# A change to a kernel

A Trainium2 kernel in raw Bass. Each change is traced through the code before it is run; then its result is given, and at the end why.

## The inputs

From the reference program:

~~~python
kernel_name = 'mk_flamingo_gated_d2_seqx_r4_65f1d5'
~~~

The reference program's inputs, by name, type and shape:

~~~text
x: float32 [16, 256, 256]
ctx_2048: float32 [16, 256, 512]
mask_BxS2_if0: int32 [16, 256]
g_xattn: float32 [2]
g_ffn: float32 [2]
L0_xattn_Wq: float32 [256, 1024]
L0_xattn_Wkv: float32 [512, 2048]
L0_xattn_null_kv: float32 [2, 64]
L0_xattn_Wout: float32 [1024, 256]
L0_xattn_ln_scale: float32 [256]
L0_xattn_ln_bias: float32 [256]
L0_ffn_w1: float32 [1024, 256]
L0_ffn_b1: float32 [1024]
L0_ffn_w2: float32 [256, 1024]
L0_ffn_b2: float32 [256]
L1_xattn_W_in: float32 [256, 256]
L1_xattn_b_in: float32 [256]
L1_xattn_g_res: float32 [256]
L1_xattn_g_init: float32 [512]
L1_ffn_router_scale: float32 [256]
L1_ffn_router_w: float32 [256, 8]
L1_ffn_gating_w: float32 [8, 2, 512, 256]
L1_ffn_linear_w: float32 [8, 512, 256]
L1_ffn_per_expert_scale: float32 [8]
~~~

## The kernel

This version passes the check below. Parts that the changes do not touch are left out, as marked.

~~~python
import numpy as np
import concourse.bass as bass
from concourse import mybir
from contextlib import ExitStack
FP32 = mybir.dt.float32
FP16 = mybir.dt.float16
FP8 = mybir.dt.float8e4
I32 = mybir.dt.int32
U32 = mybir.dt.uint32
ALU = mybir.AluOpType
ACT = mybir.ActivationFunctionType
AX = mybir.AxisListType
P = 128
NB, NTOK, D = 16, 256, 256
CTX = 512
HEADS, DH = 16, 64
INNER = HEADS * DH
HID0 = 4 * D
E, HID, TOPK = 8, 512, 2
TT = NTOK // P
KD, KC, KF, KH0 = D // P, CTX // P, INNER // P, HID0 // P
PAIRS = HEADS // 2
NTOKENS = NB * NTOK
WS = 64.0
SM = DH ** -0.5
LOGP = np.float32(-0.001)
DT = float(-np.log(-np.expm1(LOGP)))
BCOEF = float(np.exp(LOGP))
EXPERT_ROWS = NTOKENS
N_TILES = NTOKENS * TOPK // P + E
TABLE_COLS = ((E - 1) * EXPERT_ROWS + N_TILES * P + P - 1) // P
# ... lines 32 to 46 stand in the diff
    def __init__(self, half, par):
        self.half, self.par = half, par
# ... lines 49 to 53 left out
class WorkBanks:
# ... lines 55 to 57 left out
        self.full = [list(c) for c in self.count]
# ... lines 59 to 61 left out
    def units(self, parts, base):
        at, local, pos = {}, [[0] * NWORK, [0] * NWORK], 0
        for name, halved, part in UNITS:
# ... lines 65 to 83 left out
        self.full = self.count
# ... lines 85 to 87 left out
        self.base = self.count if isinstance(step, int) else self.full + (step - 1) * self.per
# ... lines 89 to 97 left out
def at_least(eng, sem, value):
    if not (isinstance(value, int) and value <= 0):
        eng.wait_ge(sem, value)
# ... lines 101 to 103 left out
    one = view[bass.ds(n, 1)]
    return one.rearrange("o p a b -> (o p) a b") if len(one.shape) == 4 else one.rearrange("o p a -> (o p) a")
def pick1(i):
    return slice(i, i + 1) if isinstance(i, int) else bass.ds(i, 1)
VECTOR_STEPS = 55
POOL_STEPS = 19
def build(nc, x, ctx, lens, g_xattn, g_ffn, Wq, Wkv, null_kv, Wout, ln_scale, ln_bias, w1, b1, w2, b2,
          W_in, b_in, g_res, g_init, router_scale, router_w, gating_w, linear_w, expert_scale, out):
    es = ExitStack()
    with es:
        phase = [es]
        def sb(name, shape, dt=FP32):
# ... lines 116 to 130 left out
        before = sb("before", [P, P], FP16)
# ... lines 132 to 152 left out
        Wqh, Wql = sb("Wqh", [P, KD, INNER], FP16), sb("Wql", [P, KD, INNER], FP16)
        Wkh, Wkl = sb("Wkh", [P, KC, 2 * INNER], FP16), sb("Wkl", [P, KC, 2 * INNER], FP16)
        Woh, Wol = sb("Woh", [P, KF, D], FP16), sb("Wol", [P, KF, D], FP16)
        W1h, W1l = sb("W1h", [P, KD, HID0], FP16), sb("W1l", [P, KD, HID0], FP16)
# ... lines 157 to 161 left out
        b1c = sb("b1c", [P, KH0])
# ... lines 163 to 167 left out
        bidx = sb("bidx", [P, 2, NB])
        cx = [sb(f"cx{i}", [P, TT, CTX]) for i in range(2)]
# ... lines 170 to 195 left out
        xn = sb("xn", [P, TT, D])
        xTh, xTl = sb("xTh", [P, KD, NTOK], FP16), sb("xTl", [P, KD, NTOK], FP16)
        cTh, cTl = sb("cTh", [P, KC, NTOK], FP16), sb("cTl", [P, KC, NTOK], FP16)
        qh = [sb(f"qh{i}", [P, KF, NTOK], FP16) for i in range(2)]
        ql = [sb(f"ql{i}", [P, KF, NTOK], FP16) for i in range(2)]
        kh = [sb(f"kh{i}", [P, KF, NTOK], FP16) for i in range(2)]
        kl = [sb(f"kl{i}", [P, KF, NTOK], FP16) for i in range(2)]
        vh = [sb(f"vh{i}", [P, TT, INNER], FP16) for i in range(2)]
        vl = [sb(f"vl{i}", [P, TT, INNER], FP16) for i in range(2)]
# ... lines 205 to 209 left out
        prob = sb("prob", [P, 2, TT, NTOK])
        mx = sb("mx", [P, 2, TT])
        nm = sb("nm", [P, 2, TT])
        rs = sb("rs", [P, 2, TT])
        d0 = sb("d0", [P, 2, TT])
        p0 = sb("p0", [P, 2, TT])
# ... lines 216 to 218 left out
        p0T = sb("p0T", [HEADS, NTOK])
        pTh, pTl = sb("pTh", [P, 2, 2, NTOK], FP16), sb("pTl", [P, 2, 2, NTOK], FP16)
# ... lines 221 to 223 left out
        x1Th, x1Tl = sb("x1Th", [P, KD, NTOK], FP16), sb("x1Tl", [P, KD, NTOK], FP16)
        hq = sb("hq", [P, KH0, NTOK], FP8)
        x2 = sb("x2", [P, TT, D])
        xh = sb("xh", [P, TT, D])
        xhTh, xhTl = sb("xhTh", [P, KD, NTOK], FP16), sb("xhTl", [P, KD, NTOK], FP16)
        onehot = sb("onehot", [P, 2, NTOK], FP16)
        bnd = sb("bnd", [P, NTOK])
        bcur = sb("bcur", [P, 2, 1])
        bcur2 = sb("bcur2", [P, 2])
        cum = sb("cum", [P, NTOK])
        arg = sb("arg", [P, 2, NTOK])
        dec = sb("dec", [P, 2, NTOK])
        x3 = sb("x3", [P, TT, D])
        x4 = sb("x4", [P, TT, D])
        x4T = sb("x4T", [P, KD, NTOK])
        st = {n: sb("st_" + n, [P, TT, 6]) for n in ("ln1", "lno", "ln2", "ln3", "ln4")}
        mv = {n: sb("mv_" + n, [P, TT, 2]) for n in st}
        rstd = {n: sb("rstd_" + n, [P, TT]) for n in st}
# ... lines 242 to 257 left out
        dl = sb("dl", [P, TT, 1])
        wk = sb("wk", [P, TT, TOPK])
# ... lines 260 to 263 left out
        gsp = sb("gsp", [P, 2, KD, HID], FP16)
# ... lines 265 to 280 left out
        S = [pb("S0"), pb("S1")]
        T = [pb("T0"), pb("T1")]
        O = pb("O")
        W = [pb(f"W{i}") for i in range(NWORK)]
# ... lines 285 to 301 left out
        full = [sem(f"work_full{k}") for k in range(NWORK)]
        half = [sem(f"work_high{k}") for k in range(NWORK)]
        free = [sem(f"work_free{k}") for k in range(NWORK)]
# ... lines 305 to 309 left out
        s_nrm = {n: sem("norm_" + n) for n in ("ln1", "ln2", "ln3", "ln4")}
        s_sim = [sem("scores0"), sem("scores1")]
        s_max = [sem("max0"), sem("max1")]
        s_exp = [sem("exp0"), sem("exp1")]
        s_d0 = sem("null_arg")
        s_p0 = sem("null_exp")
        s_prob = sem("prob_normed")
        s_pT = [sem("probT0"), sem("probT1")]
        s_pTh = [sem("probT_high0"), sem("probT_high1")]
        s_pTl = [sem("probT_low0"), sem("probT_low1")]
        s_pv = sem("attn_out")
        s_oh = sem("attn_high")
        s_ol = sem("attn_low")
# ... lines 323 to 330 left out
        s_argm = sem("decay_arg")
        s_dec = sem("decay_exp")
# ... lines 333 to 335 left out
        s_dl = sem("logit_gap")
        s_e1 = sem("second_exp")
        s_rec = sem("records_ready")
        s_scat = [sem(f"records_out{i}") for i in range(TT * TOPK)]
        s_x3o, s_x4o = sem("x3_out"), sem("x4_out")
        s_lsp = sem("linear_split")
        s_go, s_lo = sem("gating_out"), sem("linear_out")
        s_bcur = sem("boundaries_picked")
# ... lines 344 to 347 left out
        s_xp, s_xgh, s_xgl = sem("rows_T"), sem("rows_T_high"), sem("rows_T_low")
# ... lines 349 to 401 left out
        def wait_apart(eng, sem, value):
            if isinstance(value, int):
                at_least(eng, sem, value)
            else:
                value = eng.compute_val(value)
                eng.wait_ge(s_init, 1)
                eng.wait_ge(sem, value)
# ... lines 409 to 492 left out
            def link(ins):
                made[0] += 1
                ins.then_inc(s_made, 1)
                pool.wait_ge(s_made, made[0])
# ... lines 497 to 527 left out
                def link(ins):
                    n = own.add()
                    ins.then_inc(s_pool, 1)
                    wait_apart(pool, s_pool, n)
# ... lines 532 to 610 left out
        def _(act):
            A = nc.scalar.activation
# ... lines 613 to 617 left out
            def natural_out(dst, unit, scale=1.0, **form):
                act.wait_ge(s_upe, unit)
                A(dst, banks_of[unit][:, :], ACT.Copy, scale=scale, **form).then_inc(s_uact, 1)
# ... lines 621 to 636 left out
            act.wait_ge(s_init, 1)
            work = WorkBanks()
# ... lines 639 to 648 stand in the diff
                    A(dst, W[k][:, :], ACT.Copy, scale=scale).then_inc(half[k], 1)
# ... lines 650 to 736 stand in the diff
                act.wait_ge(s_scat[c], 16 * NB)
            def table_in(i, r):
                at = act.value_load(row0[0:1, pick1(i)], min_val=0, max_val=TABLE_ROWS - P)
                act.dma_start(trow[r][:, :], table_d[bass.ds(at, P), :]).then_inc(s_tab[r], 16)
            def x_high(i, r):
                act.wait_ge(s_xp, i + 1)
                A(xgh[r % 2][:, :, :].rearrange("p a b -> p (a b)"), XP[:, 0:D], ACT.Copy).then_inc(s_xgh, 1)
            def tile(i, quarter, r, front, back):
# ... lines 745 to 748 left out
                if back:
                    act.wait_ge(s_ap, i)
                    at_least(act, s_lin, i - 1)
                    A(aH[:, :], AP_[:, :], ACT.Copy).then_inc(s_ah, 1)
                if front:
                    act.wait_ge(s_g0, i + 1)
                    at_least(act, s_act, i)
                    A(gel[:, :], G0[:, :], ACT.Gelu_apprx_tanh, scale=1 / WS).then_inc(s_gel, 1)
# ... lines 757 to 763 left out
        def _(pe):
# ... lines 765 to 769 left out
            def tr(o, src, n=P):
                return nc.tensor.transpose(o, src, ident[0:n, 0:n])
# ... lines 772 to 782 left out
            def w2_unit(unit, m):
                for c in range(4):
                    ins = tr(banks_of[unit][:, c * P:(c + 1) * P],
                             w2s[:, c % 2, (2 * m + c // 2) * P:(2 * m + c // 2 + 1) * P])
                ins.then_inc(s_upe, 1)
# ... lines 788 to 811 left out
            def step(i, parts):
                work.begin(i.n, parts)
                nxt, post = i.shift(1), i.shift(-1)
                N_, B_ = nxt.par, i.par
                def bank(name, m=0):
                    k, nfull, _ = work.at[name][m]
                    at_least(pe, free[k], nfull - 1)
                    return W[k], full[k]
                def evicted(name, m=0):
                    k, nfull, _ = work.at[name][m]
                    pe.wait_ge(free[k], nfull)
# ... lines 823 to 835 left out
                def prob_T(j):
                    pe.wait_ge(s_prob, i.n * 8 + j + 1)
                    for h in range(2):
                        at_least(pe, s_pTl[h], i.n * 8 + j)
                        for t in range(TT):
                            for kt in range(2):
                                ins = tr(T[h][:, kt * NTOK + t * P:kt * NTOK + (t + 1) * P],
                                         prob[:, h, t, kt * P:(kt + 1) * P])
                        ins.then_inc(s_pT[h], 1)
                def values(j):
                    if j % 2 == 0:
                        at_least(pe, s_ol, i.n * 4 + j // 2)
                    for h in range(2):
                        pe.wait_ge(s_pTl[h], i.n * 8 + j + 1)
# ... lines 850 to 858 left out
                    ins.then_inc(s_pv, 1)
                def p0T_unit():
                    o, s = bank("p0T")
# ... lines 862 to 876 stand in the diff
                    for k in range(KD):
                        for t in range(TT):
                            ins = tr(o[:, k * NTOK + t * P:k * NTOK + (t + 1) * P], src[:, t, k * P:(k + 1) * P])
                    ins.then_inc(s, 1)
                def columns(name, m, wh, wl, kk, xh_, xl_, off=0):
                    o, s = bank(name, m)
                    for f in range(2):
                        c = slice(off + (2 * m + f) * P, off + (2 * m + f + 1) * P)
                        for k in range(kk):
# ... lines 886 to 891 stand in the diff
                    o, s = bank("v", m)
                    tok = slice((m // 2) * P, (m // 2 + 1) * P)
                    c = slice(INNER + (m % 2) * 512, INNER + (m % 2 + 1) * 512)
                    for k in range(KC):
                        ins = mm3(o[:, :], cTh[:, k, tok], cTl[:, k, tok], Wkh[:, k, c], Wkl[:, k, c],
                                  k == 0, k == KC - 1)
                    ins.then_inc(s, 1)
# ... lines 899 to 916 left out
                def w2_unit():
                    for k, nfull, _ in work.at["w1"]:
                        wait_apart(pe, free[k], nfull)
                    k, nfull, _ = work.at["w2"][0]
# ... lines 921 to 927 left out
                def count_unit():
                    pe.wait_ge(s_hot, post.n + 1)
                    o, s = bank("count")
                    M(o[:, 0:NTOK], ones16[:, :], onehot[:, 0, :], start=True, stop=False)
                    M(o[:, 0:NTOK], ones16[:, :], onehot[:, 1, :], start=False, stop=True).then_inc(s, 1)
                def win_unit():
# ... lines 934 to 951 left out
                def logits_unit():
                    evicted("x4T")
                    o, s = bank("logits")
                    for t in range(TT):
                        for k in range(KD):
                            ins = M(o[:, t * E:(t + 1) * E], x4T[:, k, t * P:(t + 1) * P], rw[:, k, :],
                                    start=(k == 0), stop=(k == KD - 1))
                    ins.then_inc(s, 1)
                def rank_unit():
                    pe.wait_ge(s_ms, post.n + 1)
                    o, s = bank("rank")
                    M(o[:, 0:E], before[:, :], msel[:, 0, :], start=True, stop=True)
                    M(o[:, E:2 * E], before[:, :], msel[:, 1, :], start=True, stop=False)
# ... lines 965 to 1040 stand in the diff
                pe.wait_ge(s_xg[r], 16 * (quarter + 1))
                at_least(pe, s_xgl, i)
                for k in range(KD):
# ... lines 1044 to 1085 left out
        def _(dve):
            V = nc.vector
            made = [0]
            def link(ins):
                made[0] += 1
                ins.then_inc(s_madev, 1)
                dve.wait_ge(s_madev, made[0])
# ... lines 1093 to 1115 left out
            def low(n):
                dve.wait_ge(s_high, n + 1)
                V.scalar_tensor_tensor(chunks[n][2], stg[n % 2], WS, chunks[n][1], ALU.mult, ALU.subtract)\
                    .then_inc(s_stage, 1)
# ... lines 1120 to 1148 left out
            work = WorkBanks()
            def step(i, parts):
                own.begin(i.n)
                work.begin(i.n, parts)
                nxt, post = i.shift(1), i.shift(-1)
# ... lines 1154 to 1156 left out
                def link(ins):
                    dve.wait_ge(s_step, done(ins))
                def low(name, m, dst, hi, scale=1.0):
                    k, _, nhalf = work.at[name][m]
                    dve.wait_ge(half[k], nhalf)
                    V.scalar_tensor_tensor(dst, W[k][:, :], scale, hi, ALU.mult, ALU.subtract).then_inc(free[k], 1)
                def flat(ap):
                    return ap.rearrange("p a b -> p (a b)")
# ... lines 1165 to 1171 left out
                def normed(name, b, dst, src, scale):
                    dve.wait_ge(s_rstd[name], b.n + 1)
                    for t in range(TT):
                        ins = V.tensor_scalar(dst[:, t, :], src[t], mv[name][:, t, 0:1], scale[:, t:t + 1],
                                              ALU.subtract, ALU.mult)
                    return ins
                def tiles(buf):
                    return [buf[:, t, :] for t in range(TT)]
                def attn_low(m):
# ... lines 1181 to 1187 stand in the diff
                        V.scalar_tensor_tensor(nm[:, h, :], mx[:, h, :], -SM, ns0[i.par][:, :, 2 * j + h],
                                               ALU.mult, ALU.min).then_inc(s_max[h], 1)
                    for h in range(2):
                        dve.wait_ge(s_max[h], i.n * 8 + j + 1)
# ... lines 1192 to 1197 stand in the diff
                    link(V.tensor_tensor(den[:, :, :], rs[:, :, :], p0[:, :, :], ALU.add))
                    link(V.reciprocal(rden[:, :, :], den[:, :, :]))
                    V.tensor_tensor(p0n[i.par][:, :, 2 * j:2 * j + 2].rearrange("p t h -> p h t"), p0[:, :, :],
# ... lines 1201 to 1205 left out
                def attn_out():
                    k, nfull, _ = work.at["wout"][0]
# ... lines 1208 to 1217 stand in the diff
                    link(ins)
                    dve.wait_ge(s_xb, post.n + 1)
                    link(V.tensor_tensor(x1[:, :, :], x1[:, :, :], xb[:, :, :], ALU.add))
                    stats("ln2", tiles(x1))
                def ffn_out():
                    k, nfull, _ = work.at["w2"][0]
                    dve.wait_ge(full[k], nfull)
                    for t in range(TT):
                        ins = V.tensor_tensor(o16[:, t, :], W[k][:, t * D:(t + 1) * D], bq_b[:, :], ALU.add)
                    ins.then_inc(free[k], 1)
                    dve.wait_ge(free[k], nfull)
# ... lines 1229 to 1231 left out
                def boundaries():
                    k, nfull, _ = work.at["count"][0]
                    dve.wait_ge(full[k], nfull)
                    V.tensor_scalar(bnd[:, :], W[k][:, 0:NTOK], 1.0, None, ALU.min).then_inc(free[k], 1)
                    dve.wait_ge(free[k], nfull)
                    V.tensor_tensor_scan(cum[:, :], bnd[:, :], zrow[:, :], 0.0, ALU.add, ALU.add).then_inc(s_cum, 1)
                def second_attn_out():
                    k, nfull, _ = work.at["win"][0]
                    dve.wait_ge(full[k], nfull)
                    dve.wait_ge(s_x2b, post.n + 1)
                    at_least(dve, s_x3o, 16 * post.n)
                    V.scalar_tensor_tensor(flat(x3[:, :, :]), W[k][:, :], tgs[:, 2:3], flat(xb[:, :, :]),
                                           ALU.mult, ALU.add).then_inc(free[k], 1)
                    dve.wait_ge(free[k], nfull)
                    stats("ln4", tiles(x3))
                def select():
                    k, nfull, _ = work.at["logits"][0]
                    dve.wait_ge(full[k], nfull)
                    for t in range(TT):
                        ins = V.tensor_scalar(lg[:, t, :], W[k][:, t * E:(t + 1) * E], rr["ln4"][:, t:t + 1], None, ALU.mult)
# ... lines 1252 to 1256 left out
                    V.tensor_tensor(dl[:, :, :], mx8[:, :, 1:2], mx8[:, :, 0:1], ALU.subtract).then_inc(s_dl, 1)
# ... lines 1258 to 1265 left out
                def weigh():
# ... lines 1267 to 1269 left out
                    dve.wait_ge(s_e1, post.n + 1)
# ... lines 1271 to 1273 left out
                    for c in range(TT * TOPK):
                        at_least(dve, s_scat[c], 16 * post.n)
                    V.tensor_tensor(rec[:, :, 1].bitcast(FP32), flat(wk[:, :, :]), esc[:, :], ALU.mult)
# ... lines 1277 to 1385 stand in the diff
            def link(ins):
                made_b[0] += 1
                ins.then_inc(s_tiles, 1)
                dve.wait_ge(s_tiles, made_b[0])
# ... lines 1390 to 1449 left out
    for i, (shape, dtype) in enumerate(_OUTS):
# ... lines 1451 to 1456 left out
~~~

## The check

Each version is built for the chip and then run in the instruction-level simulator with its race detector on. The run must end, and the outputs must be finite and agree with the reference within bounds. A version can fail by a data race, a semaphore race, a deadlock, NaN or inf, wrong values, a read of memory that it has not written, or a refusal by the build. The simulator fills memory that was never written with NaN and refuses most reads of bytes that still belong to an earlier tile.

## Change 1, to the kernel above

~~~diff
--- before.py
+++ after.py
@@ -32,15 +32,15 @@
 TABLE_ROWS = TABLE_COLS * P
 ALL_ROWS = NTOKENS + P
 PRE, ATTN, POST = "pre", "attn", "post"
-UNITS = [("p0T", False, POST), ("ctxT", True, PRE), ("ctxT", True, PRE), ("xT", True, PRE), ("wout", False, POST),
-         ("q", True, PRE), ("q", True, PRE), ("q", True, PRE), ("q", True, PRE), ("s0", False, PRE),
-         ("x1T", True, POST), ("k", True, PRE),
+UNITS = [("p0T", False, POST), ("ctxT", True, PRE), ("wout", False, POST), ("ctxT", True, PRE),
+         ("xT", True, PRE), ("k", True, PRE), ("q", True, PRE), ("q", True, PRE),
+         ("k", True, PRE), ("x1T", True, POST), ("q", True, PRE), ("q", True, PRE), ("s0", False, PRE),
          ("w1", False, POST), ("w1", False, POST), ("w1", False, POST), ("w1", False, POST),
          ("k", True, PRE), ("w2", False, POST), ("count", False, POST),
-         ("k", True, PRE), ("k", True, PRE), ("xhT", True, POST),
+         ("k", True, PRE), ("v", True, PRE), ("xhT", True, POST),
          ("v", True, PRE), ("win", False, POST),
-         ("x4T", False, POST), ("v", True, PRE), ("gT", True, ATTN), ("gT", True, ATTN),
-         ("logits", False, POST), ("v", True, PRE), ("v", True, PRE), ("rank", False, POST)]
+         ("v", True, PRE), ("v", True, PRE), ("x4T", False, POST), ("logits", False, POST),
+         ("gT", True, ATTN), ("gT", True, ATTN), ("rank", False, POST)]
 NWORK = 3
 LOOP_STEPS = NB - 4
 class Batch:
@@ -639,10 +639,6 @@
             def step(i, parts):
                 work.begin(i.n, parts)
                 nxt, post = i.shift(1), i.shift(-1)
-                def halved(name, dst, scale=1.0):
-                    for m, (k, nfull, _) in enumerate(work.at[name]):
-                        act.wait_ge(full[k], nfull)
-                        A(dst(m), W[k][:, :], ACT.Copy, scale=scale).then_inc(half[k], 1)
                 def one(name, m, dst, scale=1.0):
                     k, nfull, _ = work.at[name][m]
                     act.wait_ge(full[k], nfull)
@@ -650,87 +646,110 @@
                 def attn_high(m):
                     act.wait_ge(s_pv, i.n * 8 + 2 * m + 2)
                     A(aTh[:, 2 * m:2 * m + 2, :].rearrange("p a b -> p (a b)"), O[:, :], ACT.Copy).then_inc(s_oh, 1)
+                def flat(ap):
+                    return ap.rearrange("p a b -> p (a b)")
+                def prob_high(j):
+                    for h in range(2):
+                        act.wait_ge(s_pT[h], i.n * 8 + j + 1)
+                        at_least(act, s_pv, i.n * 8 + j)
+                        A(flat(pTh[:, h, :, :]), T[h][:, :], ACT.Copy).then_inc(s_pTh[h], 1)
+                def exps(j):
+                    for h in range(2):
+                        act.wait_ge(s_max[h], i.n * 8 + j + 1)
+                        at_least(act, s_pT[h], i.n * 8 + j)
+                        for t in range(TT):
+                            ins = A(prob[:, h, t, :], S[h][:, t * NTOK:(t + 1) * NTOK], ACT.Exp,
+                                    bias=nm[:, h, t:t + 1], scale=SM, accum_out=rs[:, h, t:t + 1])
+                        ins.then_inc(s_exp[h], 1)
+                    act.wait_ge(s_d0, i.n * 8 + j + 1)
+                    A(p0[:, :, :], d0[:, :, :], ACT.Exp).then_inc(s_p0, 1)
+                def whole(name, dst):
+                    k, nfull, _ = work.at[name][0]
+                    act.wait_ge(full[k], nfull)
+                    A(dst, W[k][0:dst.shape[0], 0:dst.shape[1]], ACT.Copy).then_inc(free[k], 1)
+                def q_high(m):
+                    one("q", m, flat(qh[nxt.par][:, 2 * m:2 * m + 2, :]), 1 / WS)
+                def k_high(m):
+                    one("k", m, flat(kh[nxt.par][:, 2 * m:2 * m + 2, :]), 1 / WS)
+                def v_high(m):
+                    one("v", m, vh[nxt.par][:, m // 2, (m % 2) * 512:(m % 2 + 1) * 512], 1 / WS)
+                pre, post_, attn = PRE in parts, POST in parts, ATTN in parts
                 for j in range(PAIRS):
-                    if ATTN in parts:
-                        for h in range(2):
-                            act.wait_ge(s_max[h], i.n * 8 + j + 1)
-                            at_least(act, s_pT[h], i.n * 8 + j)
-                            for t in range(TT):
-                                ins = A(prob[:, h, t, :], S[h][:, t * NTOK:(t + 1) * NTOK], ACT.Exp,
-                                        bias=nm[:, h, t:t + 1], scale=SM, accum_out=rs[:, h, t:t + 1])
-                            ins.then_inc(s_exp[h], 1)
-                        act.wait_ge(s_d0, i.n * 8 + j + 1)
-                        A(p0[:, :, :], d0[:, :, :], ACT.Exp).then_inc(s_p0, 1)
-                        if j in (2, 4, 6):
-                            if j == 2 and POST in parts:
-                                k, nfull, _ = work.at["wout"][0]
-                                act.wait_ge(full[k], nfull)
-                            attn_high(j // 2 - 1)
+                    if attn and j:
+                        prob_high(j - 1)
+                    if j == 1 and pre:
+                        one("xT", 0, flat(xTh[:, :, :]))
+                    if attn:
+                        exps(j)
                     if j == 0:
-                        if POST in parts:
-                            k, nfull, _ = work.at["p0T"][0]
-                            act.wait_ge(full[k], nfull)
-                            A(p0T[:, :], W[k][0:HEADS, 0:NTOK], ACT.Copy).then_inc(free[k], 1)
-                        if PRE in parts:
+                        if post_:
+                            whole("p0T", p0T[:, :])
+                        if pre:
                             act.wait_ge(s_c[nxt.par], 16 * (nxt.half + 1))
-                            for m in range(2):
-                                one("ctxT", m, cTh[:, 2 * m:2 * m + 2, :].rearrange("p a b -> p (a b)"))
-                            one("xT", 0, xTh[:, :, :].rearrange("p a b -> p (a b)"))
+                            one("ctxT", 0, flat(cTh[:, 0:2, :]))
                             at_least(act, s_rstd["ctx"], nxt.n)
                             for t in range(TT):
                                 ins = A(sq[:, t, :], cx[nxt.par][:, t, :], ACT.Square, accum_out=css[:, t:t + 1])
                             ins.then_inc(s_css, 1)
-                    if j == 1:
-                        if PRE in parts:
-                            for m in range(4):
-                                one("q", m, qh[nxt.par][:, 2 * m:2 * m + 2, :].rearrange("p a b -> p (a b)"), 1 / WS)
-                        if POST in parts:
-                            one("x1T", 0, x1Th[:, :, :].rearrange("p a b -> p (a b)"))
+                            one("ctxT", 1, flat(cTh[:, 2:4, :]))
+                    if j == 1 and pre:
+                        k_high(0)
+                        q_high(0)
+                        q_high(1)
                     if j == 2:
-                        if PRE in parts:
-                            one("k", 0, kh[nxt.par][:, 0:2, :].rearrange("p a b -> p (a b)"), 1 / WS)
-                        if POST in parts:
-                            for m in range(4):
-                                k, nfull, _ = work.at["w1"][m]
-                                wait_apart(act, full[k], nfull)
-                                for f in range(2):
-                                    ins = A(hq[:, 2 * m + f, :], W[k][:, f * NTOK:(f + 1) * NTOK], ACT.Relu,
-                                            bias=b1c[:, 2 * m + f:2 * m + f + 1], scale=1 / WS,
-                                            saturate=False)
-                                ins.then_inc(free[k], 1)
-                    if j in (3, 4) and PRE in parts:
-                        for m in ((1,), (2, 3))[j - 3]:
-                            one("k", m, kh[nxt.par][:, 2 * m:2 * m + 2, :].rearrange("p a b -> p (a b)"), 1 / WS)
-                    if j == 4 and POST in parts:
-                        one("xhT", 0, xhTh[:, :, :].rearrange("p a b -> p (a b)"))
-                        act.wait_ge(s_argm, post.n + 1)
-                        A(dec[:, :, :], dec[:, :, :], ACT.Exp, scale=DT).then_inc(s_dec, 1)
-                    if j in (5, 6, 7) and PRE in parts:
-                        if j == 6 and POST in parts:
-                            k, nfull, _ = work.at["x4T"][0]
-                            act.wait_ge(full[k], nfull)
-                            A(x4T[:, :, :].rearrange("p a b -> p (a b)"), W[k][:, :], ACT.Copy).then_inc(free[k], 1)
-                        for m in ((0,), (1,), (2, 3))[j - 5]:
-                            one("v", m, vh[nxt.par][:, m // 2, (m % 2) * 512:(m % 2 + 1) * 512], 1 / WS)
-                    elif j == 6 and POST in parts:
-                        k, nfull, _ = work.at["x4T"][0]
-                        act.wait_ge(full[k], nfull)
-                        A(x4T[:, :, :].rearrange("p a b -> p (a b)"), W[k][:, :], ACT.Copy).then_inc(free[k], 1)
-                    if j == 6 and ATTN in parts:
-                        at_least(act, s_go, 16 * i.n)
-                        for m in range(2):
-                            one("gT", m, gsp[:, 0, m, :], WS)
-                    if j == 7 and POST in parts:
-                        act.wait_ge(s_dl, post.n + 1)
-                        A(wk[:, :, 1:2], dl[:, :, :], ACT.Exp).then_inc(s_e1, 1)
-                    if ATTN in parts:
-                        for h in range(2):
-                            act.wait_ge(s_pT[h], i.n * 8 + j + 1)
-                            at_least(act, s_pv, i.n * 8 + j)
-                            A(pTh[:, h, :, :].rearrange("p a b -> p (a b)"), T[h][:, :], ACT.Copy)\
-                                .then_inc(s_pTh[h], 1)
-                if ATTN in parts:
-                    attn_high(3)
+                        if pre:
+                            k_high(1)
+                        if attn:
+                            if post_:
+                                k, nfull, _ = work.at["wout"][0]
+                                act.wait_ge(full[k], nfull)
+                            attn_high(0)
+                        if post_:
+                            one("x1T", 0, flat(x1Th[:, :, :]))
+                        if pre:
+                            q_high(2)
+                            q_high(3)
+                    if j == 3 and post_:
+                        for m in range(4):
+                            k, nfull, _ = work.at["w1"][m]
+                            wait_apart(act, full[k], nfull)
+                            for f in range(2):
+                                ins = A(hq[:, 2 * m + f, :], W[k][:, f * NTOK:(f + 1) * NTOK], ACT.Relu,
+                                        bias=b1c[:, 2 * m + f:2 * m + f + 1], scale=1 / WS, saturate=False)
+                            ins.then_inc(free[k], 1)
+                    if j == 4:
+                        if pre:
+                            k_high(2)
+                        if attn:
+                            attn_high(1)
+                    if j == 5:
+                        if pre:
+                            k_high(3)
+                            v_high(0)
+                        if post_:
+                            one("xhT", 0, flat(xhTh[:, :, :]))
+                            act.wait_ge(s_argm, post.n + 1)
+                            A(dec[:, :, :], dec[:, :, :], ACT.Exp, scale=DT).then_inc(s_dec, 1)
+                    if j == 6:
+                        if pre:
+                            v_high(1)
+                        if attn:
+                            attn_high(2)
+                    if j == 7:
+                        if pre:
+                            v_high(2)
+                            v_high(3)
+                        if post_:
+                            whole("x4T", flat(x4T[:, :, :]))
+                        if attn:
+                            prob_high(j)
+                            at_least(act, s_go, 16 * i.n)
+                            for m in range(2):
+                                one("gT", m, gsp[:, 0, m, :], WS)
+                            attn_high(3)
+                        if post_:
+                            act.wait_ge(s_dl, post.n + 1)
+                            A(wk[:, :, 1:2], dl[:, :, :], ACT.Exp).then_inc(s_e1, 1)
             all_steps(act, [work], step)
             act.wait_ge(s_end, 1)
             for c in range(TT * TOPK):
@@ -862,15 +881,14 @@
                     for t in range(TT):
                         ins = tr(o[0:HEADS, t * P:(t + 1) * P], p0n[post.par][:, t, :])
                     ins.then_inc(s, 1)
-                def ctxT_units():
+                def ctxT_unit(m):
                     pe.wait_ge(s_c[N_], 16 * (nxt.half + 1))
-                    for m in range(2):
-                        o, s = bank("ctxT", m)
-                        for k in range(2):
-                            for t in range(TT):
-                                ins = tr(o[:, k * NTOK + t * P:k * NTOK + (t + 1) * P],
-                                         cx[N_][:, t, (2 * m + k) * P:(2 * m + k + 1) * P])
-                        ins.then_inc(s, 1)
+                    o, s = bank("ctxT", m)
+                    for k in range(2):
+                        for t in range(TT):
+                            ins = tr(o[:, k * NTOK + t * P:k * NTOK + (t + 1) * P],
+                                     cx[N_][:, t, (2 * m + k) * P:(2 * m + k + 1) * P])
+                    ins.then_inc(s, 1)
                 def rows_T(name, src, ready):
                     pe.wait_ge(*ready)
                     o, s = bank(name)
@@ -886,6 +904,10 @@
                             ins = mm3(o[:, f * NTOK:(f + 1) * NTOK], wh[:, k, c], wl[:, k, c],
                                       xh_[:, k, :], xl_[:, k, :], k == 0, k == kk - 1)
                     ins.then_inc(s, 1)
+                def q_unit(m):
+                    columns("q", m, Wqh, Wql, KD, xTh, xTl)
+                def w1_unit(m):
+                    columns("w1", m, W1h, W1l, KD, x1Th, x1Tl)
                 def k_unit(m):
                     columns("k", m, Wkh, Wkl, KC, cTh, cTl)
                 def v_unit(m):
@@ -965,76 +987,82 @@
                     M(o[:, E:2 * E], ones16[:, :], msel[:, 0, :], start=False, stop=True)
                     M(o[:, 2 * E:3 * E], ones16[:, :], msel[:, 0, :], start=True, stop=False)
                     M(o[:, 2 * E:3 * E], ones16[:, :], msel[:, 1, :], start=False, stop=True).then_inc(s, 1)
-                if ATTN in parts:
-                    for k in range(NWORK):
-                        at_least(pe, free[k], work.base[0][k])
+                pre, post_, attn = PRE in parts, POST in parts, ATTN in parts
                 for j in range(PAIRS):
-                    if ATTN in parts:
+                    if attn:
                         scores(j)
                         if j:
-                            values(j - 1)
-                    pre, post_ = PRE in parts, POST in parts
+                            prob_T(j - 1)
                     if j == 0:
                         if post_:
                             p0T_unit()
                         if pre:
-                            ctxT_units()
-                            rows_T("xT", xn, (s_nrm["ln1"], nxt.n + 1))
+                            ctxT_unit(0)
                         if post_:
                             wout_unit()
-                    if j == 1:
-                        if pre:
-                            evicted("xT")
-                            for m in range(4):
-                                columns("q", m, Wqh, Wql, KD, xTh, xTl)
+                        if pre:
+                            ctxT_unit(1)
+                    if j == 1 and pre:
+                        rows_T("xT", xn, (s_nrm["ln1"], nxt.n + 1))
+                        evicted("ctxT", 0)
+                        evicted("ctxT", 1)
+                        k_unit(0)
+                    if j == 2 and pre:
+                        k_unit(1)
+                    if j == 3 and post_:
+                        evicted("x1T")
+                        w1_unit(0)
+                        w1_unit(1)
+                    if j == 4 and pre:
+                        k_unit(2)
+                    if j == 5 and pre:
+                        k_unit(3)
+                    if j == 6 and pre:
+                        v_unit(1)
+                    if j == 7 and pre:
+                        v_unit(2)
+                    if attn and j:
+                        values(j - 1)
+                    if j == 1 and pre:
+                        evicted("xT")
+                        q_unit(0)
+                        q_unit(1)
+                    if j == 2:
+                        if post_:
+                            rows_T("x1T", xh, (s_nrm["ln2"], post.n + 1))
+                        if pre:
+                            q_unit(2)
+                            q_unit(3)
                             s0_unit()
-                        if post_:
-                            rows_T("x1T", xh, (s_nrm["ln2"], post.n + 1))
-                    if j == 2:
-                        if pre:
-                            for m in range(2):
-                                evicted("ctxT", m)
-                            k_unit(0)
-                        if post_:
-                            evicted("x1T")
-                            for m in range(4):
-                                columns("w1", m, W1h, W1l, KD, x1Th, x1Tl)
-                    if j == 3:
-                        if pre:
-                            k_unit(1)
-                        if post_:
-                            w2_unit()
-                            count_unit()
-                    if j == 4:
-                        if pre:
-                            k_unit(2)
-                            k_unit(3)
+                    if j == 3 and post_:
+                        w1_unit(2)
+                        w1_unit(3)
+                    if j == 4 and post_:
+                        w2_unit()
+                        count_unit()
+                    if j == 5:
+                        if pre:
+                            v_unit(0)
                         if post_:
                             rows_T("xhT", xh, (s_nrm["ln3"], post.n + 1))
-                    if j == 5:
-                        if pre:
-                            v_unit(0)
-                        if post_:
-                            win_unit()
-                    if j == 6:
+                    if j == 6 and post_:
+                        win_unit()
+                    if j == 7:
+                        if pre:
+                            v_unit(3)
                         if post_:
                             rows_T("x4T", x4, (s_nrm["ln4"], post.n + 1))
-                        if pre:
-                            v_unit(1)
-                        if ATTN in parts:
+                        if attn:
+                            prob_T(j)
+                        if post_:
+                            logits_unit()
+                        if attn:
                             gating_units()
-                    if j == 7:
-                        if post_:
-                            logits_unit()
-                        if pre:
-                            v_unit(2)
-                            v_unit(3)
+                            values(j)
                         if post_:
                             rank_unit()
-                    if ATTN in parts:
-                        prob_T(j)
-                if ATTN in parts:
-                    values(PAIRS - 1)
+                if pre:
+                    evicted("v", 3)
             all_steps(pe, [work], step)
             pe.wait_ge(s_end, 1)
             def x_T(i, quarter, r):
@@ -1181,7 +1209,7 @@
                     dve.wait_ge(s_oh, i.n * 4 + m + 1)
                     V.scalar_tensor_tensor(flat(aTl[:, 2 * m:2 * m + 2, :]), O[:, :], 1.0,
                                            flat(aTh[:, 2 * m:2 * m + 2, :]), ALU.mult, ALU.subtract).then_inc(s_ol, 1)
-                def softmax(j):
+                def maxima(j):
                     for h in range(2):
                         dve.wait_ge(s_sim[h], i.n * 8 + j + 1)
                         link(V.tensor_reduce(mx[:, h, :], S[h][:, :].rearrange("p (t k) -> p t k", t=TT), AX.X, ALU.max))
@@ -1192,6 +1220,12 @@
                     V.tensor_tensor(d0[:, :, :], nm[:, :, :],
                                     ns0[i.par][:, :, 2 * j:2 * j + 2].rearrange("p t h -> p h t"),
                                     ALU.subtract).then_inc(s_d0, 1)
+                def prob_low(j):
+                    for h in range(2):
+                        dve.wait_ge(s_pTh[h], i.n * 8 + j + 1)
+                        V.scalar_tensor_tensor(flat(pTl[:, h, :, :]), T[h][:, :], 1.0, flat(pTh[:, h, :, :]),
+                                               ALU.mult, ALU.subtract).then_inc(s_pTl[h], 1)
+                def divide(j):
                     dve.wait_ge(s_p0, i.n * 8 + j + 1)
                     for h in range(2):
                         dve.wait_ge(s_exp[h], i.n * 8 + j + 1)
@@ -1208,10 +1242,12 @@
                     dve.wait_ge(full[k], nfull)
                     src = [W[k][:, t * D:(t + 1) * D] for t in range(TT)]
                     stats("lno", src)
-                def attn_out_rest():
+                def attn_out_normed():
                     k, nfull, _ = work.at["wout"][0]
                     src = [W[k][:, t * D:(t + 1) * D] for t in range(TT)]
                     normed("lno", post, x1, src, rstd["lno"]).then_inc(free[k], 1)
+                def add_residual():
+                    k, nfull, _ = work.at["wout"][0]
                     dve.wait_ge(free[k], nfull)
                     for t in range(TT):
                         ins = V.tensor_tensor(x1[:, t, :], x1[:, t, :], sc_b[:, :], ALU.mult)
@@ -1277,109 +1313,126 @@
                     link(V.tensor_copy(rec[:, :, 0].rearrange("p (t k) -> p t k", k=TOPK),
                                        tokid[:, :].unsqueeze(2).broadcast_to([P, TT, TOPK])))
                     link(V.tensor_scalar(tokid[:, :], tokid[:, :], NTOK, None, ALU.add))
-                def place():
+                def rank():
                     k, nfull, _ = work.at["rank"][0]
                     dve.wait_ge(full[k], nfull)
                     link(V.tensor_tensor(rk[:, :, :], W[k][:, 0:2 * E].rearrange("p (t e) -> p t e", t=TT),
                                          table_at[:, :].unsqueeze(1).broadcast_to([P, TT, E]), ALU.add))
                     V.tensor_tensor(table_at[:, :], W[k][:, 2 * E:3 * E], table_at[:, :], ALU.add).then_inc(free[k], 1)
+                def place():
                     for kk in range(TOPK):
                         ins = V.tensor_tensor(pr[:, kk:TT * TOPK:TOPK, :], oh[:, kk:TT * TOPK:TOPK, :], rk[:, :, :], ALU.mult)
                     link(ins)
                     link(V.tensor_reduce(slotf[:, :], pr[:, :, :], AX.X, ALU.add))
                     V.tensor_copy(slot[:, :], slotf[:, :]).then_inc(s_rec, 1)
+                def q_low(m):
+                    low("q", m, flat(ql[nxt.par][:, 2 * m:2 * m + 2, :]), flat(qh[nxt.par][:, 2 * m:2 * m + 2, :]), 1 / WS)
+                def k_low(m):
+                    low("k", m, flat(kl[nxt.par][:, 2 * m:2 * m + 2, :]), flat(kh[nxt.par][:, 2 * m:2 * m + 2, :]), 1 / WS)
+                def v_low(m):
+                    c = slice((m % 2) * 512, (m % 2 + 1) * 512)
+                    low("v", m, vl[nxt.par][:, m // 2, c], vh[nxt.par][:, m // 2, c], 1 / WS)
+                pre, post_, attn = PRE in parts, POST in parts, ATTN in parts
                 for j in range(PAIRS):
-                    if j == 0 and PRE in parts:
+                    if j == 1 and post_:
+                        attn_out_normed()
+                    if attn:
+                        maxima(j)
+                    if j == 0 and pre:
                         dve.wait_ge(s_x[nxt.par], 16 * (nxt.half + 1))
                         stats("ln1", tiles(xl[nxt.par]))
-                    if ATTN in parts:
-                        softmax(j)
-                        if j in (2, 4, 6):
-                            if j == 2 and POST in parts:
-                                k, nfull, _ = work.at["wout"][0]
-                                dve.wait_ge(full[k], nfull)
-                            attn_low(j // 2 - 1)
+                    if j == 1 and pre:
+                        low("xT", 0, flat(xTl[:, :, :]), flat(xTh[:, :, :]))
+                    if attn and j:
+                        prob_low(j - 1)
+                    if j == 7 and post_:
+                        at_least(dve, s_x4o, 16 * post.n)
+                        normed("ln4", post, x4, tiles(x3), rstd["ln4"]).then_inc(s_nrm["ln4"], 1)
+                    if attn:
+                        divide(j)
                     if j == 0:
-                        if PRE in parts:
+                        if pre:
+                            low("ctxT", 0, flat(cTl[:, 0:2, :]), flat(cTh[:, 0:2, :]))
                             normed("ln1", nxt, xn, tiles(xl[nxt.par]), rstd["ln1"]).then_inc(s_nrm["ln1"], 1)
-                            for m in range(2):
-                                low("ctxT", m, flat(cTl[:, 2 * m:2 * m + 2, :]), flat(cTh[:, 2 * m:2 * m + 2, :]))
-                            low("xT", 0, flat(xTl[:, :, :]), flat(xTh[:, :, :]))
-                        if POST in parts:
+                        if post_:
                             attn_out()
+                        if pre:
+                            low("ctxT", 1, flat(cTl[:, 2:4, :]), flat(cTh[:, 2:4, :]))
                     if j == 1:
-                        if POST in parts:
+                        if pre:
+                            k_low(0)
+                        if post_:
+                            add_residual()
+                        if pre:
+                            q_low(0)
+                            q_low(1)
+                    if j == 2:
+                        if post_:
                             normed("ln2", post, xh, tiles(x1), rstd["ln2"]).then_inc(s_nrm["ln2"], 1)
-                            link(V.tensor_copy(bcur[:, :, :], bidx[:, :, pick1(post.n)]))
-                            V.tensor_copy(bcur2[:, :], flat(bcur[:, :, :])).then_inc(s_bcur, 1)
-                        if PRE in parts:
-                            for m in range(4):
-                                low("q", m, flat(ql[nxt.par][:, 2 * m:2 * m + 2, :]),
-                                    flat(qh[nxt.par][:, 2 * m:2 * m + 2, :]), 1 / WS)
+                        if pre:
+                            k_low(1)
+                        if attn:
+                            attn_low(0)
+                        if post_:
+                            low("x1T", 0, flat(x1Tl[:, :, :]), flat(x1Th[:, :, :]))
+                        if pre:
+                            q_low(2)
+                            q_low(3)
                             k, nfull, _ = work.at["s0"][0]
                             dve.wait_ge(full[k], nfull)
                             V.tensor_scalar(flat(ns0[nxt.par][:, :, :]), W[k][:, 0:TT * HEADS], -SM / WS, None, ALU.mult)\
                                 .then_inc(free[k], 1)
-                        if POST in parts:
-                            low("x1T", 0, flat(x1Tl[:, :, :]), flat(x1Th[:, :, :]))
-                    if j == 2 and PRE in parts:
-                        low("k", 0, flat(kl[nxt.par][:, 0:2, :]), flat(kh[nxt.par][:, 0:2, :]), 1 / WS)
-                    if j == 3:
-                        if PRE in parts:
-                            low("k", 1, flat(kl[nxt.par][:, 2:4, :]), flat(kh[nxt.par][:, 2:4, :]), 1 / WS)
-                        if POST in parts:
+                        if post_:
+                            link(V.tensor_copy(bcur[:, :, :], bidx[:, :, pick1(post.n)]))
+                            V.tensor_copy(bcur2[:, :], flat(bcur[:, :, :])).then_inc(s_bcur, 1)
+                    if j == 4:
+                        if pre:
+                            k_low(2)
+                        if attn:
+                            attn_low(1)
+                        if post_:
                             ffn_out()
                             boundaries()
-                    if j == 4:
-                        if POST in parts:
+                    if j == 5:
+                        if pre:
+                            k_low(3)
+                        if post_:
                             normed("ln3", post, xh, tiles(x2), s3).then_inc(s_nrm["ln3"], 1)
-                        if PRE in parts:
-                            for m in (2, 3):
-                                low("k", m, flat(kl[nxt.par][:, 2 * m:2 * m + 2, :]),
-                                    flat(kh[nxt.par][:, 2 * m:2 * m + 2, :]), 1 / WS)
-                        if POST in parts:
+                        if pre:
+                            v_low(0)
+                        if post_:
                             low("xhT", 0, flat(xhTl[:, :, :]), flat(xhTh[:, :, :]))
                             dve.wait_ge(s_dec, post.n + 1)
                             V.scalar_tensor_tensor(flat(dec[:, :, :]), flat(arg[:, :, :]), 0.0, flat(dec[:, :, :]),
                                                    ALU.is_le, ALU.mult).then_inc(s_gt, 1)
-                    if j == 5:
-                        if PRE in parts:
-                            low("v", 0, vl[nxt.par][:, 0, 0:512], vh[nxt.par][:, 0, 0:512], 1 / WS)
-                        if POST in parts:
+                    if j == 6:
+                        if pre:
+                            v_low(1)
+                        if attn:
+                            attn_low(2)
+                        if post_:
                             second_attn_out()
-                    if j == 6:
-                        if POST in parts:
-                            at_least(dve, s_x4o, 16 * post.n)
-                            normed("ln4", post, x4, tiles(x3), rstd["ln4"]).then_inc(s_nrm["ln4"], 1)
-                        if PRE in parts:
+                    if j == 7:
+                        if pre:
                             dve.wait_ge(s_rstd["ctx"], nxt.n + 1)
                             for t in range(TT):
                                 ins = V.scalar_tensor_tensor(u[nxt.par][:, t, :], cx[nxt.par][:, t, 0:D], rc[:, t:t + 1],
                                                              gi_b[:, :], ALU.mult, ALU.mult)
                             ins.then_inc(s_u, 1)
-                            low("v", 1, vl[nxt.par][:, 0, 512:1024], vh[nxt.par][:, 0, 512:1024], 1 / WS)
-                        if ATTN in parts:
+                            v_low(2)
+                            v_low(3)
+                        if attn:
+                            prob_low(j)
+                        if post_:
+                            select()
+                        if attn:
                             for m in range(KD):
                                 low("gT", m, gsp[:, 1, m, :], gsp[:, 0, m, :], WS)
-                    if j == 7:
-                        if POST in parts:
-                            select()
-                        if PRE in parts:
-                            for m in (2, 3):
-                                c = slice((m % 2) * 512, (m % 2 + 1) * 512)
-                                low("v", m, vl[nxt.par][:, 1, c], vh[nxt.par][:, 1, c], 1 / WS)
-                        if POST in parts:
+                            attn_low(3)
+                        if post_:
+                            rank()
                             weigh()
                             place()
-                    if ATTN in parts:
-                        for h in range(2):
-                            dve.wait_ge(s_pTh[h], i.n * 8 + j + 1)
-                            V.scalar_tensor_tensor(flat(pTl[:, h, :, :]), T[h][:, :], 1.0, flat(pTh[:, h, :, :]),
-                                                   ALU.mult, ALU.subtract).then_inc(s_pTl[h], 1)
-                    if j == 0 and POST in parts:
-                        attn_out_rest()
-                if ATTN in parts:
-                    attn_low(3)
                 own.end(i.n, parts)
             all_steps(dve, [own, work], step)
             made_b = [0]
~~~

### Trace

1. The hunks, in order.
- UNITS: new order of the 32 work units over banks W[0..2], semaphores full/half/free.
- ACT step: `halved` is removed; `prob_high`, `exps`, `whole` and the q/k/v highs become helpers. `prob_high(j-1)` now runs before `exps(j)`. Buffers: T, pTh, prob, p0, xTh, cTh, hq, x4T, gsp.
- PE: `ctxT_unit(m)` is split; q and w1 get helpers. The step body is reordered, and `prob_T(j-1)` moves to trip j. The wait on `work.base[0][k]` goes and `evicted("v", 3)` arrives at the end.
- - DVE: softmax becomes `maxima` and `divide`, and the inline pTl loop becomes `prob_low`; `attn_out_rest` is cut in two; `place` is split into `rank` and `place`; the body is reordered.

2. Does PE issue the units in UNITS order? If it did not, `at_least(pe, free[k], nfull - 1)` would wait on a later unit. PE issues:
- j0: p0T, ctxT0, wout, ctxT1.
- j1: xT, k0, q0, q1.
- j2: k1, x1T, q2, q3, s0.
- j3: w1 four times.
- j4: k2, w2, count.
- j5: k3, v0, xhT.
- j6: v1, win.
- j7: v2, v3, x4T, logits, gT0, gT1, rank.

This equals the list entry for entry: 32 before, 32 after, with 2 ctxT, 4 q, 4 k, 4 v, 4 w1 and 2 gT. The bank assignment lines are left out. With a plain rotation by three over a full step, the banks are p0T 0, ctxT0 1, wout 2, ctxT1 0, xT 1, k0 2, q0 0, q1 1, k1 2, x1T 0, q2 1, q3 2, s0 0, w1 1/2/0/1, k2 2, w2 0, count 1, k3 2, v0 0, xhT 1, v1 2, win 0, v2 1, v3 2, x4T 0, logits 1, gT 2/0, rank 1.

3. First trip, j=0 and j=1: is there a cycle around wout? PE's p0T is evicted by ACT after `exps(0)`. ctxT1 (bank 0) needs only that eviction. ACT takes ctxT0, Square, ctxT1. PE's wout sits before ctxT1 and needs data of the previous step plus p0T. DVE takes ctxT0 low, `normed("ln1")`, `attn_out()`, ctxT1 low, so no wait points backwards. At j=1, PE's k0 (bank 2) waits for wout's free, which `attn_out_normed()` gives before `maxima(1)`. PE has `scores(1)`, `prob_T(0)` and xT ahead of k0, and none of them needs k0. DVE's xT low waits for ACT's xT high, placed before `exps(1)`; `divide(1)` follows. The q units need `evicted("xT")`, which DVE gives before `divide(1)`. This closes.

4. `add_residual()` waits `free[k] >= nfull` for wout, but `k_low(0)` on the same bank has already raised free to nfull+1. Could the wait be met by the wrong increment? PE issues k0 only after free reached nfull, so wout's increment is always the earlier one. The value is monotone, and x1's producer is the instruction that raised it to nfull. It is safe, and redundant in steps with PRE.

5. Softmax pipeline, middle trip j=4 of a batch with base N=8n.
- PE: `scores(4)`, `prob_T(3)` with `pe.wait_ge(s_prob, N+4)` and s_pTl >= N+3 (`prob_low(2)`, trip 3), k2, `values(3)`.
- ACT: `prob_high(3)` waits s_pT N+4 and s_pv N+3 (`values(2)`, trip 3). `exps(4)` then waits s_pT N+4, which protects prob and rs.
- DVE: `maxima(4)` rewrites nm and d0. `divide(3)` already waited on s_exp and s_p0, so ACT has finished reading both.
- `prob_low(3)` writes pTl after s_pTh, which itself came after `values(2)`.

T[h] is rewritten only after s_pTl. Every wait is on something issued earlier.

6. O bank and aTh: `values(2)` (trip 3) needs s_ol 4n+1, which is `attn_low(0)` at j=2. ACT's `attn_high(0)` needs s_pv N+2 from `values(1)`, issued before PE's x1T in trip 2. `values(4)` and `values(6)` find `attn_low(1)` at j=4 and `attn_low(2)` at j=6. The wout wait was dropped in DVE's attn_low, but `attn_out()` has `dve.wait_ge(full[k], nfull)` at j=0 of the same step, and ACT keeps its own wait. No race on aTh or aTl.

7. Trips 2 to 6, bank reuse.
- j2: q3 waits for k1 (`k_low(1)` precedes `attn_low(0)`); s0 waits for x1T, whose `normed("ln2")` needs only add_residual of j1.
- j3: the fourth w1 waits for the first, freed by ACT after `exps(3)`.
- j4: w2 waits for all w1; `values(3)` is issued ahead of it, so `attn_high(1)` is not blocked.
- j5: v0 needs w2 freed by `ffn_out()` at j4; xhT needs count freed by `boundaries()`.
- j6: win needs v0, freed at j5.

bcur moves from j1 to j2, still ahead of count. Pool's body is left out. The statistics keep their old relative order (ln1, lno, ln2, bcur, ln3, cum, ln4, u), and nothing DVE does between `normed("ln2")` and the new place of bcur takes a printed Pool signal.

8. Last trip, j=7. PE: `scores(7)`, `prob_T(6)`, v2, `values(6)`, v3, x4T, `prob_T(7)`, logits, gT, `values(7)`, rank.
- x4T needs `normed("ln4")`, placed before `divide(7)`. `prob_T(7)` needs `divide(7)`, which needs `exps(7)`, placed before v2 in ACT. ACT's x4T precedes `prob_high(7)`.
- DVE's `prob_low(7)` comes before `select()`, so `values(7)` does not depend on rank. gT1 (bank 0) follows the x4T eviction by ACT.
- `rank()` comes after `attn_low(3)`, and `weigh()` waits s_e1, which ACT raises after `attn_high(3)`.

`weigh()` now lies between writing rk and reading it. The rk write is linked, and the printed lines of `weigh()` do not touch rk. No cycle.

9. The removed base wait: who now orders `scores(0)` after `ql`/`kl` of the next batch? `evicted("v", 3)` waits for v3's low. On DVE it follows every q_low, k_low, s0 and v_low, and it waited on ACT's high, which follows all the other q, k and v highs. The Trainium skill (PSUM) calls the VectorE and ScalarE queues strict FIFO, though the VectorE page warns that adjacent dependent operations still need a semaphore. These writes end before a semaphore-gated later instruction: in full steps PE also meets each bank's free count when x4T (0), logits (1) and gT0 (2) claim their banks. In the PRE-only first step v0 to v2 are behind v3's own half wait and counted frees. Steps without PRE write no new q, k or v. In later steps every first unit on a bank keeps its own `nfull - 1` wait.

10. Buffers with moved lifetimes. Could rc be overwritten before u reads it at j=7? The next css follows ACT's `exps(0)`, which follows DVE's `maxima(0)` of the next step, after u. vh[nxt.par] was last read by `values(7)` of the prior step, and ACT has passed that s_pv at `attn_high(3)`. gsp keeps `at_least(act, s_go, 16 * i.n)`.

11. Legality and counts. `whole` reads `W[k][0:16, 0:256]` for p0T and `[0:128, 0:512]` for x4T, both inside a 2 KiB bank. The linked DVE instructions are moved, with none added or dropped, so VECTOR_STEPS = 55 stays consistent. No buffer is added.

12. Weighing: no cycle, race or lost producer was found. The riskiest new access is `scores(0)` reading the next batch's low halves without the base wait, closed by `evicted("v", 3)`. What remains is the left-out Pool and sync bodies. The forecast is that the version passes.

Verdict before the run: it passes the check (chance of passing: 82 in 100).

### Result

The version passed the check.

## Why change 1 passed

A near version failed with a data race:

~~~text
RaceCondition: Single-core race (core 0)
WRITE(u0) without proper synchronization with prior op READ(u0) which is PE instruction #1282, but this WRITE is only synchronized with PE instructions through #1267.
Prior Instruction I-4362 :  PE Matmult out=[dt.float32@W0_set+256:[[512, 128], [1, 256]]] in=[dt.float32@u0_set:[[512, 128], [1, 256]], dt.float32@dec_set+128:[[512, 128], [1, 128]]] start_tensor_calc=False stop_tensor_calc=False tile_size=(128, 128) tile_position=(0, 0) 
[cut]
~~~

From that version to this one:

~~~diff
--- before.py
+++ after.py
@@ -1411,4 +1411,7 @@
                         if attn:
                             attn_low(2)
+                        if post_:
+                            second_attn_out()
+                    if j == 7:
                         if pre:
                             dve.wait_ge(s_rstd["ctx"], nxt.n + 1)
@@ -1417,8 +1420,4 @@
                                                              gi_b[:, :], ALU.mult, ALU.mult)
                             ins.then_inc(s_u, 1)
-                        if post_:
-                            second_attn_out()
-                    if j == 7:
-                        if pre:
                             v_low(2)
                             v_low(3)
~~~

The easiest place to break was the reuse of `u`. PRE work of step n writes `u[nxt.par]`, and POST work still reads the u of batch n-1. Since n+1 and n-1 have the same parity, both are one buffer.

The reader's body, `win_unit`, is left out. The message shows it: a PE Matmult with `in=` `u0_set` and `dec_set`, and `out=` `W0_set+256`, likely the win unit, which a plain rotation puts on bank 0.

In this version DVE runs `second_attn_out()` at j=6, whose `dve.wait_ge(full[k], nfull)` waits for the finished win unit. It writes u at j=7, so the reads are over. The order u after `second_attn_out()` also stood in the kernel before the change.

The near version wrote u before `second_attn_out()` in the j=6 block. DVE was then ordered with PE only through #1267, while the reader was #1282. The whole difference between the two is that the u write moves from before `second_attn_out()` in trip 6 to trip 7, behind that wait and, in steps with ATTN, behind trip 7's softmax waits as well.

The rule comes from the message: a write needs synchronization with the earlier read on another engine. The Trainium skill's architecture overview likewise calls engines independent unless a semaphore stands between them. The chip was not run for either version.

The trace in hindsight. The forecast was right. Steps 2 to 8 decided it: unit order, the softmax pipeline and bank reuse close on the printed lines, given the assumed bank rotation and left-out bodies such as those of `scores` and `win_unit`.

The gap is in step 10. About u it asked only whether rc "be overwritten before u reads it at j=7", and never who still reads the old u. Step 7 placed win at j6 but did not link it to the u write. Step 12 named `scores(0)` as the riskiest access, while the near run shows that the order of u against its old reader also had to be checked.

Step 2's banks rest on a plain rotation whose lines are left out; the message's W0 agrees with bank 0 for win. Step 7's bcur point and step 12 left the Pool and sync bodies open; the pass settles them for the simulator only.

To carry over. When a software-pipelined step is reordered, check for each double-buffered tile that the write for batch n+1 still follows a wait on the last read for batch n-1, which shares its parity; here that wait sits inside `second_attn_out()`, and in steps with ATTN `prob_low(6)` in trip 7 also waits on PE work issued after the win unit, through ACT's `prob_high(6)`.
